# A change to a kernel

A Trainium2 kernel in Tile. Each change is traced through the code before it is run; then its result is given, and at the end why.

## The inputs

From the reference program:

~~~python
kernel_name = 'mk_gnn_preln_d1_gnn_r8_fca230'
_drawn_inputs = setup_inputs
def setup_inputs(seed: int=0):
    np.random.seed(seed)
    _w = jnp.asarray
    def _rec_inputs():
        import jax
        import jax.numpy as jnp
        _gk = jax.random.key(seed)
        x = -0.000202 + 1 * jax.random.normal(jax.random.fold_in(_gk, 1), (6250, 64), jnp.float32)
        _s = jax.random.randint(jax.random.fold_in(_gk, 2), (100000,), 0, 6250, jnp.int32)
        _d = jax.random.randint(jax.random.fold_in(_gk, 3), (100000,), 0, 6250, jnp.int32)
        _loop = jnp.arange(6250, dtype=jnp.int32)
        src = jnp.concatenate([_s, _d, _loop])
        dst = jnp.concatenate([_d, _s, _loop])
        _o = jnp.argsort(dst, stable=True)
        src = src[_o]
        dst = dst[_o]
        edge_attr_64 = -5.16925e-05 + 1.00005 * jax.random.normal(jax.random.fold_in(_gk, 11), (206250, 64), jnp.float32)
        return (x, src, dst, edge_attr_64)
    x, src, dst, edge_attr_64 = _rec_inputs()
    def _L0_gnn_setup():
        import jax, jax.numpy as jnp
        import numpy as np
        N_NODES = 12500
        N_EDGES = 200000
        D = 64
        key = jax.random.key(seed)
        ks = jax.random.split(key, 7)
        x = jax.random.normal(ks[0], (N_NODES, D), dtype=jnp.float32)
        edge_index = jax.random.randint(ks[1], (2, N_EDGES), 0, N_NODES, dtype=jnp.int64)
        edge_attr = jax.random.normal(ks[2], (N_EDGES, D), dtype=jnp.float32)
        s = 1.0 / np.sqrt(D)
        W1 = jax.random.normal(ks[3], (D, D), dtype=jnp.float32) * s
        b1 = jnp.zeros((D,), dtype=jnp.float32)
        W2 = jax.random.normal(ks[4], (D, D), dtype=jnp.float32) * s
        b2 = jnp.zeros((D,), dtype=jnp.float32)
        return {'x': x, 'edge_index': edge_index, 'edge_attr': edge_attr, 'W1': W1, 'b1': b1, 'W2': W2, 'b2': b2}
    _L0_gnn_all = _L0_gnn_setup()
    _L0_gnn_in = {k: v for k, v in _L0_gnn_all.items() if k in ('W1', 'b1', 'W2', 'b2')}
    del _L0_gnn_all
    return {'x': x, 'src': src, 'dst': dst, 'edge_attr_64': edge_attr_64, 'L0_gnn_W1': _L0_gnn_in['W1'], 'L0_gnn_b1': _L0_gnn_in['b1'], 'L0_gnn_W2': _L0_gnn_in['W2'], 'L0_gnn_b2': _L0_gnn_in['b2']}
def setup_inputs(seed=0):
    import zlib
    import numpy as np
    out = dict(_drawn_inputs(seed))
    spreads = {'L0_gnn_b1': (0.0, 0.8), 'L0_gnn_b2': (0.0, 0.8)}
    factors = {}
    for name, (base, spread) in spreads.items():
        noise = np.random.default_rng([zlib.crc32(name.encode()), seed]).standard_normal(out[name].shape)
        drawn = base * np.exp(spread * noise) if base else spread * noise
        out[name] = jnp.asarray(drawn.astype(out[name].dtype))
    for name, factor in factors.items():
        out[name] = (out[name] * factor).astype(out[name].dtype)
    return out
~~~

## The kernel

This version passes the check below.

~~~python
from contextlib import ExitStack
import concourse.bass as bass
import concourse.tile as tile
from concourse import mybir
from concourse.bass import ds
from concourse.masks import make_identity
from concourse._compat import with_exitstack
F32 = mybir.dt.float32
I32 = mybir.dt.int32
I16 = mybir.dt.int16
BF16 = mybir.dt.bfloat16
F16 = mybir.dt.float16
AF = mybir.ActivationFunctionType
ALU = mybir.AluOpType
AX = mybir.AxisListType
DVE = mybir.EngineType.DVE
N, E, D = 6250, 206250, 64
P = 128
G = 6
GE = P * G
NG = E // GE
TE = E - NG * GE
TP, TG = 71, 6
assert TP * TG == TE
TJ = 3
TD = TJ * P - (TE - P)
C = NG * G
CT = TJ + 1
CP = C + G
W = 32
WB = 512
R = 4
NB = N // (P * R)
TN = N - NB * P * R
EPS = 1e-5
LOOK = 12
AHEAD = 9
LAG = 2
AB = 4
RV = 16
H = 3
PP, RR = 112, 56
NP = PP * RR
assert (PP - 1) * RR < N <= NP
LASTR = N - (PP - 1) * RR
PARTS, BB = 28, 2
assert PARTS * BB == RR
S = 32
Q = PARTS * S // P
XC = 14
RAW = 5
F0 = RAW
KS = (NG + 1 - F0) // 2
assert F0 + 2 * KS == NG + 1
SETS = 3
assert KS % SETS == 0
NCH = KS // SETS
CC = SETS * 2 * H
ROUND = 1.5 * 2 ** 23
BIAS, STEP = 4096, 512
CHECKS = [NG // 4, NG // 2, 3 * NG // 4, NG - 6]
READY = [min(NG, -(-E * P * R * (c + 1) // (N * GE)) + 1) for c in range(NB)]
@with_exitstack
def kernel_body(
    ctx: ExitStack,
    tc: tile.TileContext,
    x: bass.AP,
    src_main: bass.AP,
    src_tail: bass.AP,
    dst_main: bass.AP,
    dst_tail: bass.AP,
    edge_attr: bass.AP,
    w1: bass.AP,
    b1: bass.AP,
    w2: bass.AP,
    b2: bass.AP,
    out: bass.AP,
):
    nc = tc.nc
    ctx.enter_context(tc.manual_schedule())
    const = ctx.enter_context(tc.tile_pool(name="const", bufs=1))
    edge = ctx.enter_context(tc.tile_pool(name="edge", bufs=LOOK))
    work = ctx.enter_context(tc.tile_pool(name="work", bufs=2))
    rank = ctx.enter_context(tc.tile_pool(name="rank", bufs=2))
    dram = ctx.enter_context(tc.tile_pool(name="dram", bufs=1, space=bass.MemoryType.DRAM))
    psum = ctx.enter_context(tc.tile_pool(name="psum", bufs=2, space=bass.MemoryType.PSUM))
    src_sb = const.tile([P, CP], I32, name="src_sb")
    dst_sb = const.tile([P, CP], I32, name="dst_sb")
    FIRST = (F0 + 2 * 2 * SETS) * G
    nc.sync.dma_start(out=src_sb[:, :FIRST], in_=src_main[:, :FIRST])
    ln_stack = ExitStack()
    lnp = ln_stack.enter_context(tc.tile_pool(name="ln", bufs=2))
    x_sb = lnp.tile([PP, RR, D], F32, name="x_sb", bufs=1)
    eps_sb = const.tile([P, 1], F32, name="eps_sb")
    nc.vector.memset(eps_sb, EPS)
    low = PP // 32 * 32
    nc.vector.memset(x_sb[low:PP, LASTR:].rearrange("p r d -> p (r d)"), 0.0)
    for r in range(0, RR, XC):
        nc.sync.dma_start(
            out=x_sb[:PP - 1, r:r + XC].rearrange("p r d -> p (r d)"),
            in_=x[:(PP - 1) * RR, :].rearrange("(p r) d -> p r d", r=RR)[:, r:r + XC].rearrange("p r d -> p (r d)"),
        )
        if r == 0:
            nc.sync.dma_start(out=x_sb[PP - 1:, :LASTR].rearrange("p r d -> p (r d)"),
                              in_=x[(PP - 1) * RR:, :].rearrange("(p r) d -> p (r d)", r=LASTR))
    nc.scalar.dma_start(out=src_sb[:, FIRST:C], in_=src_main[:, FIRST:])
    warm = const.tile([P, 1], F32, name="warm")
    nc.scalar.activation(warm, eps_sb, AF.Sqrt)
    def tail_load(t_sb, tail):
        flat = tail.rearrange("p j -> (p j)")
        nc.scalar.dma_start(out=t_sb[:, CP - CT:CP - 1], in_=flat[:TJ * P].rearrange("(p j) -> p j", j=TJ))
        nc.scalar.dma_start(out=t_sb[:, CP - 1:], in_=flat[TE - P:].rearrange("(p j) -> p j", j=1))
    nc.vector.memset(src_sb[:, C:CP - CT], 0.0)
    nc.vector.memset(dst_sb[:, C:CP - CT], 0.0)
    tail_load(src_sb, src_tail)
    nc.scalar.dma_start(out=dst_sb[:, :C], in_=dst_main)
    tail_load(dst_sb, dst_tail)
    w1_sb = const.tile([P, D], F32, name="w1_sb")
    w2_sb = const.tile([D, D], F32, name="w2_sb")
    b1_sb = const.tile([D, 1], F32, name="b1_sb")
    b2_sb = const.tile([P, D], F32, name="b2_sb")
    ident = lnp.tile([P, P], F32, name="ident", bufs=1)
    make_identity(nc, ident)
    slots = const.tile([P, WB], F32, name="slots")
    nc.gpsimd.iota(slots, pattern=[[1, WB]], base=1, channel_multiplier=0,
                   allow_small_or_imprecise_dtypes=True)
    ones = const.tile([P, P], F32, name="ones")
    nc.vector.memset(ones, 1.0)
    from0 = const.tile([P, S], F32, name="from0")
    nc.gpsimd.iota(from0, pattern=[[1, S]], base=0, channel_multiplier=0, allow_small_or_imprecise_dtypes=True)
    ident_b = const.tile([P, P], BF16, name="ident_b")
    nc.vector.tensor_copy(ident_b, ident)
    ones_b = const.tile([P, P], BF16, name="ones_b")
    nc.vector.memset(ones_b, 1.0)
    upper = const.tile([P, P], BF16, name="upper")
    nc.gpsimd.affine_select(out=upper, in_=ones_b, compare_op=ALU.is_gt, fill=0.0, base=0,
                            pattern=[[1, P]], channel_multiplier=-1)
    ids = const.tile([P, Q], F32, name="ids")
    for j in range(P // S):
        nc.gpsimd.iota(ids[j * S:(j + 1) * S], pattern=[[STEP * (P // S), Q]], base=BIAS + STEP * j,
                       channel_multiplier=1, allow_small_or_imprecise_dtypes=True)
    nodes_of = const.tile([P, BB], F32, name="nodes_of")
    nc.gpsimd.iota(nodes_of, pattern=[[PP, BB]], base=1, channel_multiplier=1, allow_small_or_imprecise_dtypes=True)
    hp = const.tile([PP, RR, 3, D], BF16, name="hp")
    h_rows = dram.tile([NP, D], F32, name="h_rows")
    z = const.tile([P, N + W], F32, name="z")
    nc.vector.memset(z[D:], 0.0)
    nc.vector.memset(z[:D, N:], 0.0)
    def attr_load(ea, g):
        if g < NG:
            nc.sync.dma_start(out=ea.rearrange("p j d -> p (j d)"),
                              in_=edge_attr[g * GE:(g + 1) * GE, :].rearrange("(p j) d -> p (j d)", j=G))
        else:
            nc.sync.dma_start(out=ea[:, G - CT:G - 1].rearrange("p j d -> p (j d)"),
                              in_=edge_attr[C * P:(C + TJ) * P, :].rearrange("(p j) d -> p (j d)", j=TJ))
            nc.sync.dma_start(out=ea[:, G - 1, :], in_=edge_attr[E - P:, :])
    def gather(xg, idx, n, rows):
        for j in range(n):
            nc.gpsimd.indirect_dma_start(
                out=xg[:, j, :], out_offset=None, in_=rows[:, :],
                in_offset=bass.IndirectOffsetOnAxis(ap=idx[:, j:j + 1], axis=0))
    def first_col(g):
        return 0 if g < NG else G - CT
    def pool_cols(g):
        return G - H if g >= F0 else G
    def load(g):
        ea = edge.tile([P, G, D], F32, name="ea")
        attr_load(ea, g)
        lo, hi = first_col(g), pool_cols(g)
        if g < RAW:
            xg = lnp.tile([P, G, D], F32, name="xr", bufs=RAW)
        else:
            xg = edge.tile([P, G - H, D], F32, name="xg")
        gather(xg[:, lo:], src_sb[:, g * G + lo:g * G + hi], hi - lo, x if g < RAW else h_rows)
        return ea, xg
    def cols_of(g):
        return slice(g * G + first_col(g), (g + 1) * G)
    loaded = [load(g) for g in range(RAW)]
    part = const.tile([P, NCH, CC], BF16, name="part")
    node = const.tile([P, NCH, CC], BF16, name="node")
    code = const.tile([P, NCH, CC], F32, name="code")
    of_part = const.tile([P, PARTS], F32, name="of_part")
    nc.vector.tensor_copy(of_part, from0[:, :PARTS])
    def of_sets(t_sb, c0, c1):
        g0, g1 = F0 + c0 * 2 * SETS, F0 + c1 * 2 * SETS
        return t_sb[:, g0 * G:g1 * G].rearrange("p (g j) -> p g j", j=G)[:, :, G - H:]
    def places(c0, c1):
        n = c1 - c0
        src = of_sets(src_sb, c0, c1)
        at = lambda t: t.rearrange("p c (g j) -> p (c g) j", j=H)
        row = lnp.tile([P, n, CC], F32, name="row", bufs=1)
        off = lnp.tile([P, n, CC], F32, name="off", bufs=1)
        second = lnp.tile([P, n, CC], F32, name="second", bufs=1)
        nc.vector.tensor_scalar(at(row), src, 1.0 / RR, 0.5 / RR - 0.5, op0=ALU.mult, op1=ALU.add)
        nc.vector.tensor_scalar(row, row, ROUND, ROUND - 1.0, op0=ALU.add, op1=ALU.subtract)
        nc.vector.scalar_tensor_tensor(at(off), at(row), float(-RR), src, op0=ALU.mult, op1=ALU.add)
        nc.vector.tensor_scalar(second, off, float(PARTS - RR), None, op0=ALU.is_ge)
        nc.vector.scalar_tensor_tensor(off, second, float(-PARTS), off, op0=ALU.mult, op1=ALU.add)
        nc.vector.scalar_tensor_tensor(node[:, c0:c1], second, float(PP), row, op0=ALU.mult, op1=ALU.add)
        nc.vector.tensor_scalar(part[:, c0:c1], off, float(RR), None, op0=ALU.add)
        nc.vector.tensor_scalar(code[:, c0:c1], off, float(STEP), float(BIAS + STEP * RR), op0=ALU.mult, op1=ALU.add)
    spot_rows = dram.tile([NCH * CC, P], BF16, name="spot_rows")
    ats, counts, marks, holds, ranks, spot_i = {}, {}, {}, {}, {}, {}
    def rank_at(c):
        ats[c] = rank.tile([P, CC, PARTS], BF16, name="at")
        nc.vector.tensor_tensor(ats[c], part[:, c].unsqueeze(2).to_broadcast([P, CC, PARTS]),
                                of_part.unsqueeze(1).to_broadcast([P, CC, PARTS]), ALU.is_equal)
    def rank_count(c):
        before = psum.tile([P, 2 * SETS, H, PARTS], F32, name="rows", bufs=2)
        at = ats[c].rearrange("p (g j) m -> p g j m", j=H)
        nc.tensor.matmul(before, upper, at, start=True, stop=False)
        for d in range(1, H):
            nc.tensor.matmul(before[:, :, d:], ones_b, at[:, :, :H - d], start=False, stop=(d == H - 1))
        counts[c] = before.rearrange("p g j m -> p (g j) m")
    def rank_of(c):
        mine = rank.tile([P, CC, PARTS], F16, name="mine", bufs=1)
        nc.vector.tensor_tensor(mine, counts.pop(c), ats[c], ALU.mult)
        ranks[c] = rank.tile([P, CC], F32, name="rank_of")
        nc.vector.tensor_reduce(ranks[c], mine, AX.X, ALU.add)
        spot_i[c] = rank.tile([P, CC], I16, name="spot_i")
        nc.vector.tensor_tensor(spot_i[c], ranks[c], code[:, c], ALU.add)
    def rank_marks(c):
        marks[c] = rank.tile([P, CC, PARTS], BF16, name="marks")
        nc.vector.tensor_tensor(marks[c], ats.pop(c), node[:, c].unsqueeze(2).to_broadcast([P, CC, PARTS]), ALU.mult)
    def rank_holds(c):
        holds[c] = rank.tile([P, CC, S], BF16, name="holds")
        nc.vector.tensor_tensor(holds[c], ranks[c].unsqueeze(2).to_broadcast([P, CC, S]),
                                from0.unsqueeze(1).to_broadcast([P, CC, S]), ALU.is_equal)
    def rank_fits(c):
        mine = of_sets(slot, c, c + 1)
        nc.vector.scalar_tensor_tensor(mine, ranks.pop(c).rearrange("p (g j) -> p g j", j=H), float(S), mine,
                                       op0=ALU.is_lt, op1=ALU.mult)
    def rank_turn(c):
        turned = psum.tile([CC, P], BF16, name="rows", bufs=2)
        nc.tensor.transpose(turned, spot_i.pop(c).bitcast(BF16), ident_b)
        sp = rank.tile([CC, P], BF16, name="sp")
        nc.scalar.copy(sp, turned)
        nc.sync.dma_start(out=spot_rows[c * CC:(c + 1) * CC, :], in_=sp)
    lines = {}
    def source(c):
        ps = psum.tile([PARTS, 2 * SETS, S], F32, name="rows", bufs=2)
        mk, oh = marks.pop(c), holds.pop(c)
        for i in range(2 * SETS):
            for t in range(H):
                nc.tensor.matmul(ps[:, i], mk[:, i * H + t, :], oh[:, i * H + t, :], start=(t == 0), stop=(t == H - 1))
        col = rank.tile([PARTS, 2 * SETS * S], I16, name="source")
        nc.scalar.copy(col, ps.rearrange("m i s -> m (i s)"))
        lines[c] = dram.tile([SETS, PARTS, 2 * S], I16, name="source_row", bufs=3)
        nc.sync.dma_start(out=lines[c].rearrange("k m s -> m k s"), in_=col.rearrange("m (k s) -> m k s", k=SETS))
    def ln_head(r):
        n = XC
        xv = x_sb[:, r:r + n]
        s = lnp.tile([PP, n], F32, name="ln_s")
        nc.vector.tensor_reduce(s, xv, AX.X, ALU.add)
        nc.vector.tensor_scalar_mul(s, s, 1.0 / D)
        nc.vector.tensor_tensor(xv, xv, s.unsqueeze(2).to_broadcast([PP, n, D]), ALU.subtract)
        sq = lnp.tile([PP, n, D], F32, name="ln_sq")
        nc.scalar.activation(sq, xv, AF.Square)
        return r, sq
    def ln_rows(r, sq):
        n = XC
        h = x_sb[:, r:r + n]
        v = lnp.tile([PP, n], F32, name="ln_v")
        nc.vector.tensor_reduce(v, sq, AX.X, ALU.add)
        nc.scalar.activation(v, v, AF.Sqrt, bias=eps_sb[:PP], scale=1.0 / D)
        nc.vector.reciprocal(v, v)
        nc.vector.scalar_tensor_tensor(h, h, 0.0, v.unsqueeze(2).to_broadcast([PP, n, D]),
                                       op0=ALU.max, op1=ALU.mult)
        nc.sync.dma_start(
            out=h_rows.rearrange("(p r) d -> p r d", r=RR)[:, r:r + n].rearrange("p r d -> p (r d)"),
            in_=h.rearrange("p r d -> p (r d)"),
        )
        return r, h
    def ln_turn(r, h):
        zv = z[:D, :NP].rearrange("d (p r) -> d p r", r=RR)
        for i in range(0, XC, 4):
            n = min(4, XC - i)
            pt = psum.tile([D, 4, PP], F32, name="rows", bufs=2)
            for u in range(n):
                nc.tensor.transpose(pt[:, u, :], h[:, i + u, :], ident[:PP, :PP])
            nc.scalar.copy(zv[:, :, r + i:r + i + n], pt[:, :n].rearrange("d u p -> d p u"))
    def ln_parts(r, h):
        hv = hp[:, r:r + XC]
        rest = lnp.tile([PP, XC, D], F32, name="rest")
        nc.scalar.copy(hv[:, :, 0], h)
        yield
        nc.vector.tensor_tensor(rest, h, hv[:, :, 0], ALU.subtract)
        nc.scalar.copy(hv[:, :, 1], rest)
        yield
        nc.vector.tensor_tensor(hv[:, :, 2], rest, hv[:, :, 1], ALU.subtract)
    def combine(xg, ea, n):
        nc.vector.tensor_tensor(xg[:, :n], xg[:, :n], ea[:, :n], ALU.add)
        msg = work.tile([P, G, D], F32, name="msg", bufs=3)
        nc.scalar.activation(msg[:, :n], xg[:, :n], AF.Relu)
        return msg
    left = const.tile([P, CP], I16, name="left")
    flag = const.tile([1, 1], I32, name="flag")
    most = const.tile([P, len(CHECKS)], F32, name="most")
    def find_left(i):
        lo = CHECKS[i - 1] * G if i else 0
        hi = CHECKS[i] * G if i + 1 < len(CHECKS) else CP
        lf, sl = left[:, lo:hi], slot[:, lo:hi]
        nc.vector.tensor_scalar(lf, sl, 1.0, None, op0=ALU.is_lt)
        nc.vector.scalar_tensor_tensor(lf, sl, float(W), lf, op0=ALU.is_gt, op1=ALU.add)
        nc.vector.scalar_tensor_tensor(lf, dst_sb[:, lo:hi], 1.0, lf, op0=ALU.add, op1=ALU.mult)
        if hi == CP:
            nc.vector.memset(left[:TD, CP - 1:], 0.0)
        nc.vector.tensor_reduce(most[:, i:i + 1], lf, AX.X, ALU.max)
        if hi < CP:
            return
        nc.vector.tensor_reduce(most[:, :1], most, AX.X, ALU.max)
        pf = psum.tile([P, R * D], F32, name="rows", bufs=2)
        nc.tensor.matmul(pf[0:1, 0:1], most[:, :1], ones[:, 0:1], start=True, stop=True)
        done = const.tile([1, NG + 1], F32, name="done")
        for c in range(-1, NB):
            to = READY[c + 1] + 1 if c + 1 < NB else NG + 1
            fr = READY[c] + 1 if c >= 0 else 0
            if fr < to:
                nc.vector.memset(done[:, fr:to], float(P * R * (c + 1)))
        nc.vector.tensor_tensor(done, base, done, ALU.is_lt)
        late = const.tile([1, 1], F32, name="late")
        nc.vector.tensor_reduce(late, done, AX.X, ALU.max)
        nc.vector.tensor_tensor(flag, late, pf[0:1, 0:1], ALU.add)
    starts = {}
    def window_start(g):
        if g % RV == 0:
            n = min(RV, NG + 1 - g)
            _, vals = nc.values_load_multi_w_load_instructions(
                dst_sb[0:1, g * G:(g + n - 1) * G + 1:G], engines=(DVE,), min_val=0, max_val=N - 1,
                skip_runtime_bounds_check_because="dst holds numbers of nodes")
            for k, v in enumerate(vals):
                starts[g + k] = v
        return starts.pop(g)
    backs, sources, spots, found, picked, halves, picks = {}, {}, {}, {}, {}, {}, {}
    def source_load(k):
        sources[k] = rank.tile([P, PARTS * 2 * S], I16, name="sources")
        nc.sync.dma_start(out=sources[k][:PP], in_=lines[k // SETS][k % SETS].rearrange("(o m) s -> o (m s)", o=1)
                          .to_broadcast([PP, PARTS * 2 * S]))
    def spot_load(k):
        spots[k] = rank.tile([P, 2 * H * P], BF16, name="spots")
        nc.sync.dma_start(out=spots[k], in_=spot_rows[k * 2 * H:(k + 1) * 2 * H, :]
                          .rearrange("(o t) s -> o (t s)", o=1).to_broadcast([P, 2 * H * P]))
    def find(k, b):
        if b == 0:
            found[k] = hot.tile([P, BB, PARTS, 2, S], BF16, name="found")
        nc.vector.tensor_scalar(found[k][:PP, b].rearrange("p m i s -> p (m i s)"), sources[k][:PP],
                                nodes_of[:PP, b:b + 1], None, op0=ALU.is_equal)
        if b == BB - 1:
            sources.pop(k)
    def back(k, q0, q1):
        if q0 == 0:
            backs[k] = hot.tile([P, Q, 2 * H, P], BF16, name="backs")
        for q in range(q0, q1):
            nc.vector.tensor_scalar(backs[k][:, q].rearrange("p t s -> p (t s)"), spots[k].bitcast(I16),
                                    ids[:, q:q + 1], None, op0=ALU.is_equal)
        if q1 == Q:
            spots.pop(k)
    J = P // S
    def slots_of(k, n0):
        ps = psum.tile([P, 2, 3 * D], F32, name="half", bufs=2)
        for u in range(2):
            i, q = divmod(n0 + u, Q)
            for b in range(BB):
                for j in range(J):
                    m = q * J + j
                    nc.tensor.matmul(ps[j * S:(j + 1) * S, u], found[k][:PP, b, m, i, :],
                                     hp[:, b * PARTS + m].rearrange("p t d -> p (t d)"),
                                     start=(b == 0), stop=(b == BB - 1))
        if n0 == 0:
            picked[k] = hot.tile([P, 2 * Q, 3 * D], BF16, name="picked")
        halves[k, n0] = ps
    def slots_out(k, n0):
        nc.scalar.copy(picked[k][:, n0:n0 + 2], halves.pop((k, n0)))
    def pick(g, cols):
        k, i = divmod(g - F0, 2)
        if cols[0] == 0:
            picks[g] = psum.tile([P, H, D], F32, name="pick", bufs=2)
        for u in cols:
            for q in range(Q):
                for t in range(3):
                    nc.tensor.matmul(picks[g][:, u], backs[k][:, q, i * H + u, :],
                                     picked[k][:, i * Q + q, t * D:(t + 1) * D],
                                     start=(q == 0 and t == 0), stop=(q == Q - 1 and t == 2))
    def norm_edges(xg):
        s = work.tile([P, G], F32, name="raw_s")
        nc.vector.tensor_reduce(s, xg, AX.X, ALU.add)
        nc.vector.tensor_scalar_mul(s, s, 1.0 / D)
        nc.vector.tensor_tensor(xg, xg, s.unsqueeze(2).to_broadcast([P, G, D]), ALU.subtract)
        sq = work.tile([P, G, D], F32, name="msg", bufs=3)
        nc.scalar.activation(sq, xg, AF.Square)
        fill()
        v = work.tile([P, G], F32, name="raw_v")
        nc.vector.tensor_reduce(v, sq, AX.X, ALU.add)
        nc.scalar.activation(v, v, AF.Sqrt, bias=eps_sb, scale=1.0 / D)
        fill()
        nc.vector.reciprocal(v, v)
        nc.vector.scalar_tensor_tensor(xg, xg, 0.0, v.unsqueeze(2).to_broadcast([P, G, D]),
                                       op0=ALU.max, op1=ALU.mult)
    aggs, hots, taken, msgs, banks = {}, {}, {}, {}, []
    def sum_into_z(g):
        at = window_start(g)
        nc.vector.tensor_tensor(z[:, ds(at, W)], z[:, ds(at, W)], aggs.pop(g), ALU.add)
    def one_hot(g):
        lo = first_col(g)
        n = G - lo
        oh = work.tile([P, G, W], F32, name="oh")
        nc.vector.tensor_tensor(
            oh[:, lo:], slot[:, cols_of(g)].unsqueeze(2).to_broadcast([P, n, W]),
            slots[:, :W].unsqueeze(1).to_broadcast([P, n, W]), ALU.is_equal)
        hots[g] = oh
    def enter(g):
        if g <= NG and g not in taken:
            taken[g] = loaded[g] if g < RAW else load(g)
    def messages(g):
        lo, m = first_col(g), pool_cols(g)
        ea, xg = taken.pop(g)
        if g < RAW:
            norm_edges(xg)
        nc.vector.tensor_tensor(ea[:, lo:m], ea[:, lo:m], xg[:, lo:m], ALU.add)
        if m < G:
            nc.vector.tensor_tensor(ea[:, m:], ea[:, m:], picks.pop(g), ALU.add)
        msg = work.tile([P, G, D], F32, name="msg", bufs=3)
        nc.scalar.activation(msg[:, lo:], ea[:, lo:], AF.Relu)
        msgs[g] = msg
    def window_sum(g):
        lo, oh, msg = first_col(g), hots.pop(g), msgs.pop(g)
        if g % AB == 0:
            banks.append(psum.tile([P, AB, W], F32, name="agg", bufs=2))
        pa = banks[-1][:, g % AB]
        for j in range(lo, G):
            i = (j - lo) % 2
            nc.tensor.matmul(pa[i * D:(i + 1) * D], msg[:, j, :], oh[:, j, :], start=(j < lo + 2), stop=(j >= G - 2))
        aggs[g] = pa
    xbs = {}
    def old_rows(c):
        n0 = c * P * R
        p, r = (P, R) if c < NB else (TN, 1)
        xb = work.tile([P, R, D], F32, name="xb")
        nc.sync.dma_start(out=xb[:p, :r].rearrange("p r d -> p (r d)"),
                          in_=x[n0:n0 + p * r, :].rearrange("(p r) d -> p (r d)", r=r))
        return xb
    def hidden(c):
        n0 = c * P * R
        p, r = (P, R) if c < NB else (TN, 1)
        p1 = psum.tile([D, P * R], F32, name="rows", bufs=2)
        nc.tensor.matmul(p1[:, :p * r], w1_sb, z[:, n0:n0 + p * r], start=True, stop=True)
        xb = xbs.pop(c) if c in xbs else old_rows(c)
        h1 = work.tile([D, R, P], F32, name="h1")
        nc.scalar.activation(h1[:, :r, :p], p1[:, :p * r].rearrange("d (p r) -> d r p", r=r), AF.Relu, bias=b1_sb)
        return h1, xb
    def result(c, h1, xb):
        n0 = c * P * R
        p, r = (P, R) if c < NB else (TN, 1)
        p2 = psum.tile([P, R * D], F32, name="rows", bufs=2)
        for k in range(r):
            nc.tensor.matmul(p2[:p, k * D:(k + 1) * D], h1[:, k, :p], w2_sb, start=True, stop=True)
        o = work.tile([P, R, D], F32, name="o")
        nc.scalar.copy(o[:p, :r].rearrange("p r d -> p (r d)"), p2[:p, :r * D])
        return o, xb
    def store(c, o, xb):
        n0 = c * P * R
        p, r = (P, R) if c < NB else (TN, 1)
        nc.vector.tensor_tensor(xb[:p, :r], xb[:p, :r], b2_sb[:p].unsqueeze(1).to_broadcast([p, r, D]), ALU.add)
        nc.vector.tensor_tensor(o[:p, :r], o[:p, :r], xb[:p, :r], ALU.add)
        nc.sync.dma_start(out=out[n0:n0 + p * r, :].rearrange("(p r) d -> p (r d)", r=r),
                          in_=o[:p, :r].rearrange("p r d -> p (r d)"))
    hid, res = {}, {}
    def blocks_behind(g):
        for c in sorted(res):
            store(c, *res.pop(c))
        for c in sorted(hid):
            res[c] = result(c, *hid.pop(c))
        for c in range(NB):
            if READY[c] == g:
                hid[c] = hidden(c)
    def chunk(i, then):
        if i % (2 * SETS) == 0 and 0 <= i // (2 * SETS) < NCH:
            then(i // (2 * SETS))
    def is_set(k):
        return 0 <= k < KS
    def half(g):
        k, i = divmod(g - F0, 2)
        first = ((0, 2), (8, 10))[i]
        later = ((4, 6), (12,))[i]
        now = is_set(k + 1)
        enter(g + AHEAD)
        if i == 0:
            if is_set(k + 3):
                source_load(k + 3)
        elif is_set(k + 3):
            spot_load(k + 3)
        if g >= 1:
            window_sum(g - 1)
        if now:
            for n0 in first:
                slots_of(k + 1, n0)
                slots_out(k + 1, n0)
        if g >= LAG:
            sum_into_z(g - LAG)
            blocks_behind(g - LAG)
        messages(g)
        if g < NG:
            pick(g + 1, (0, 1))
        if now:
            for n0 in later:
                slots_of(k + 1, n0)
                slots_out(k + 1, n0)
        if g < NG:
            pick(g + 1, (2,))
        one_hot(g)
        if i == 0:
            if is_set(k + 1):
                back(k + 1, 4, Q)
            if is_set(k + 2):
                find(k + 2, 0)
        else:
            if is_set(k + 2):
                back(k + 2, 0, 4)
                find(k + 2, 1)
        at = g - F0
        chunk(at + 14, rank_at)
        chunk(at + 13, rank_count)
        chunk(at + 12, rank_of)
        chunk(at + 11, rank_marks)
        chunk(at + 11, rank_turn)
        chunk(at + 10, rank_holds)
        chunk(at + 10, rank_fits)
        chunk(at + 9, source)
        if g in CHECKS:
            find_left(CHECKS.index(g))
    def fill():
        while split:
            if next(split[0], True) is None:
                return
            split.pop(0)
    slot = const.tile([P, CP], I16, name="slot")
    base = const.tile([1, NG + 1], F32, name="base")
    def slots_of_edges():
        nc.vector.tensor_copy(dst_sb[0:1, C:C + 1], dst_sb[0:1, CP - CT:CP - CT + 1])
        nc.vector.tensor_copy(base, dst_sb[0:1, 0:C + 1:G])
        pb = psum.tile([P, P * R], F32, name="rows", bufs=2)
        nc.tensor.matmul(pb[:, :NG + 1], ones[0:1, :], base, start=True, stop=True)
        nc.vector.scalar_tensor_tensor(
            slot[:, :C].rearrange("p (g j) -> p g j", j=G),
            dst_sb[:, :C].rearrange("p (g j) -> p g j", j=G), 1.0,
            pb[:, :NG].unsqueeze(2).to_broadcast([P, NG, G]), op0=ALU.add, op1=ALU.subtract)
        nc.vector.scalar_tensor_tensor(
            slot[:, CP - CT:], dst_sb[:, CP - CT:], 1.0,
            pb[:, NG:NG + 1].to_broadcast([P, CT]), op0=ALU.add, op1=ALU.subtract)
        nc.vector.memset(slot[:TD, CP - 1:], 0.0)
        nc.vector.memset(slot[:, C:CP - CT], 1.0)
    heads, rows = [], []
    places(0, 2)
    rank_at(0)
    rank_count(0)
    for r in range(0, RR, XC):
        heads.append(ln_head(r))
        if r == 0:
            rank_of(0)
            rank_marks(0)
            rank_holds(0)
        if len(heads) > 1:
            rows.append(ln_rows(*heads[-2]))
        if r == XC:
            rank_turn(0)
            source(0)
    rows.append(ln_rows(*heads[-1]))
    split = [ln_parts(*r) for r in rows]
    nc.sync.dma_start(out=w1_sb[:D], in_=w1)
    nc.sync.dma_start(out=w1_sb[D:], in_=w1)
    nc.sync.dma_start(out=w2_sb, in_=w2)
    nc.sync.dma_start(out=b1_sb, in_=b1.rearrange("(d o) -> d o", o=1))
    nc.sync.dma_start(out=b2_sb, in_=b2.rearrange("(o d) -> o d", o=1).to_broadcast([P, D]))
    slots_of_edges()
    for r in rows:
        ln_turn(*r)
    rank_fits(0)
    for g in range(AHEAD):
        enter(g)
    places(2, NCH)
    for k in (0, 1):
        source_load(k)
        spot_load(k)
    for g in range(RAW):
        enter(g + AHEAD)
        messages(g)
        one_hot(g)
        if g == 0:
            rank_at(1)
            rank_count(1)
        if g == 1:
            rank_of(1)
            rank_marks(1)
            rank_turn(1)
        if g == 2:
            rank_holds(1)
            rank_fits(1)
            source(1)
        if g == 3:
            rank_at(2)
            rank_count(2)
        if g >= 1:
            window_sum(g - 1)
        if g > LAG:
            sum_into_z(g - LAG - 1)
    sum_into_z(RAW - LAG - 1)
    while split:
        fill()
    ln_stack.close()
    hot = ctx.enter_context(tc.tile_pool(name="hot", bufs=2))
    find(0, 0)
    find(0, 1)
    back(0, 0, Q)
    for n0 in range(0, 2 * Q, 2):
        slots_of(0, n0)
        slots_out(0, n0)
    source_load(2)
    spot_load(2)
    pick(F0, (0, 1, 2))
    find(1, 0)
    find(1, 1)
    back(1, 0, 4)
    for g in range(F0, NG + 1):
        half(g)
    xbs[NB] = old_rows(NB)
    for c in sorted(hid):
        res[c] = result(c, *hid.pop(c))
    window_sum(NG)
    for c in sorted(res):
        store(c, *res.pop(c))
    for g in range(NG + 1 - LAG, NG + 1):
        sum_into_z(g)
    store(NB, *result(NB, *hidden(NB)))
    def all_windows(msg, lf, n):
        for w in range(0, N, WB):
            wn = min(WB, N - w)
            lw = work.tile([P, G], F32, name="lw")
            nc.vector.tensor_scalar(lw[:, :n], lf, float(w), None, op0=ALU.subtract)
            pw = psum.tile([D, WB], F32, name="rows", bufs=2)
            for j in range(n):
                ow = work.tile([P, WB], F32, name="ow")
                nc.vector.tensor_scalar(ow[:, :wn], slots[:, :wn], lw[:, j:j + 1], None, op0=ALU.is_equal)
                nc.tensor.matmul(pw[:, :wn], msg[:, j, :], ow[:, :wn], start=(j == 0), stop=(j == n - 1))
            nc.vector.tensor_tensor(z[:D, w:w + wn], z[:D, w:w + wn], pw[:, :wn], ALU.add)
    any_left = nc.values_load(flag[0:1, 0:1], min_val=0, max_val=P * N)
    with tc.If(any_left > 0):
        with tc.For_i(0, NG, 1) as i:
            idx = work.tile([P, G], I32, name="idx")
            lf = work.tile([P, G], F32, name="lf")
            nc.vector.tensor_copy(idx, src_sb[:, ds(i * G, G)])
            nc.vector.tensor_copy(lf, left[:, ds(i * G, G)])
            ea = edge.tile([P, G, D], F32, name="ea")
            nc.sync.dma_start(out=ea.rearrange("p j d -> p (j d)"),
                              in_=edge_attr[ds(i * GE, GE), :].rearrange("(p j) d -> p (j d)", j=G))
            xa = hot.tile([P, G, D], F32, name="xa")
            gather(xa, idx, G, h_rows)
            all_windows(combine(xa, ea, G), lf, G)
        ea = edge.tile([P, G, D], F32, name="ea")
        attr_load(ea, NG)
        xa = hot.tile([P, G, D], F32, name="xa")
        gather(xa[:, G - CT:], src_sb[:, CP - CT:], CT, h_rows)
        all_windows(combine(xa[:, G - CT:], ea[:, G - CT:], CT), left[:, CP - CT:], CT)
        for c in range(NB + 1):
            store(c, *result(c, *hidden(c)))
_OUTS = [((N, D), 'float32')]
def kernel(x, src, dst, edge_attr_64, L0_gnn_W1, L0_gnn_b1, L0_gnn_W2, L0_gnn_b2):
    import numpy as _np
    import concourse.bacc as _bacc
    import concourse.tile as _tile
    from concourse import mybir as _mybir
    from concourse.bass_utils import run_bass_kernel_spmd as _run
    def groups(a):
        a = _np.asarray(a)
        main = a[:NG * GE].reshape(NG, P, G).transpose(1, 0, 2).reshape(P, NG * G)
        return main, a[NG * GE:].reshape(TP, TG)
    src_main, src_tail = groups(src)
    dst_main, dst_tail = groups(dst)
    ins = {
        "x": x, "src_main": src_main, "src_tail": src_tail, "dst_main": dst_main, "dst_tail": dst_tail,
        "edge_attr": edge_attr_64, "w1": L0_gnn_W1, "b1": L0_gnn_b1, "w2": L0_gnn_W2, "b2": L0_gnn_b2,
    }
    nc = _bacc.Bacc("TRN2", target_bir_lowering=False, num_devices=1)
    arrays, args = {}, []
    for name, a in ins.items():
        a = _np.ascontiguousarray(a)
        arrays[f"in_{name}_dram"] = a
        args.append(nc.dram_tensor(f"in_{name}_dram", a.shape, _mybir.dt.from_np(a.dtype), kind="ExternalInput").ap())
    for i, (shape, dtype) in enumerate(_OUTS):
        dt = _mybir.dt.from_np(_np.dtype(dtype))
        args.append(nc.dram_tensor(f"out_{i}_dram", shape, dt, kind="ExternalOutput").ap())
    with _tile.TileContext(nc) as tc:
        kernel_body(tc, *args)
    r = _run(nc, [arrays], core_ids=[0])
    got = tuple(r.results[0][f"out_{i}_dram"] for i in range(len(_OUTS)))
    return got[0]
~~~

## The check

Each version is built for the chip and then run in the instruction-level simulator with its race detector on. The run must end, and the outputs must be finite and agree with the reference within bounds. A version can fail by a data race, a semaphore race, a deadlock, NaN or inf, wrong values, a read of memory that it has not written, or a refusal by the build. The simulator fills memory that was never written with NaN and refuses most reads of bytes that still belong to an earlier tile. Tile gives a tile its slot at its first write; tiles of one tag take their slots in the order in which the code first writes them, while other ready work may be reordered; a deadlock over slots is found when the kernel is built.

## Change 1, to the kernel above

~~~diff
--- before.py
+++ after.py
@@ -36,7 +36,7 @@
 LOOK = 12
 AHEAD = 9
 LAG = 2
-AB = 4
+AB = 8
 RV = 16
 H = 3
 PP, RR = 112, 56
@@ -373,14 +373,18 @@
         nc.scalar.copy(picked[k][:, n0:n0 + 2], halves.pop((k, n0)))
     def pick(g, cols):
         k, i = divmod(g - F0, 2)
-        if cols[0] == 0:
-            picks[g] = psum.tile([P, H, D], F32, name="pick", bufs=2)
+        ps, lo = picks[g][len(picks[g]) - 2 + (cols[0] > 0)]
         for u in cols:
             for q in range(Q):
-                for t in range(3):
-                    nc.tensor.matmul(picks[g][:, u], backs[k][:, q, i * H + u, :],
-                                     picked[k][:, i * Q + q, t * D:(t + 1) * D],
-                                     start=(q == 0 and t == 0), stop=(q == Q - 1 and t == 2))
+                nc.tensor.matmul(ps[:, u - lo, :3].rearrange("p t d -> p (t d)"), backs[k][:, q, i * H + u, :],
+                                 picked[k][:, i * Q + q], start=(q == 0), stop=(q == Q - 1))
+    def room(g):
+        ea, m = taken[g][0], G - H
+        picks[g] = []
+        for lo, n in ((0, 2), (2, 1)):
+            ps = psum.tile([P, 2, 4, D], F32, name="pick", bufs=3)
+            nc.scalar.copy(ps[:, :n, 3], ea[:, m + lo:m + lo + n])
+            picks[g].append((ps, lo))
     def norm_edges(xg):
         s = work.tile([P, G], F32, name="raw_s")
         nc.vector.tensor_reduce(s, xg, AX.X, ALU.add)
@@ -418,14 +422,15 @@
             norm_edges(xg)
         nc.vector.tensor_tensor(ea[:, lo:m], ea[:, lo:m], xg[:, lo:m], ALU.add)
         if m < G:
-            nc.vector.tensor_tensor(ea[:, m:], ea[:, m:], picks.pop(g), ALU.add)
+            for (ps, lo), n in zip(picks.pop(g), (2, 1)):
+                nc.vector.tensor_reduce(ea[:, m + lo:m + lo + n], ps[:, :n].rearrange("p j t d -> p j d t"), AX.X, ALU.add)
         msg = work.tile([P, G, D], F32, name="msg", bufs=3)
         nc.scalar.activation(msg[:, lo:], ea[:, lo:], AF.Relu)
         msgs[g] = msg
     def window_sum(g):
         lo, oh, msg = first_col(g), hots.pop(g), msgs.pop(g)
         if g % AB == 0:
-            banks.append(psum.tile([P, AB, W], F32, name="agg", bufs=2))
+            banks.append(psum.tile([P, AB, W], F32, name="agg", bufs=1))
         pa = banks[-1][:, g % AB]
         for j in range(lo, G):
             i = (j - lo) % 2
@@ -500,6 +505,7 @@
             blocks_behind(g - LAG)
         messages(g)
         if g < NG:
+            room(g + 1)
             pick(g + 1, (0, 1))
         if now:
             for n0 in later:
@@ -616,7 +622,9 @@
         slots_out(0, n0)
     source_load(2)
     spot_load(2)
-    pick(F0, (0, 1, 2))
+    room(F0)
+    pick(F0, (0, 1))
+    pick(F0, (2,))
     find(1, 0)
     find(1, 1)
     back(1, 0, 4)
~~~

### Trace

1. The hunks in order.
 - `AB` goes from 4 to 8.
 - `pick` no longer allocates. It takes `(ps, lo)` from `picks[g]` and writes 192 columns per matmul.
 - New `room(g)` allocates two `[P, 2, 4, D]` PSUM tiles, tag `pick`, bufs=3, and copies `ea` into plane 3.
 - `messages` replaces one add with two `tensor_reduce` calls from PSUM into `ea[:, m:]`.
 - `window_sum` allocates tag `agg` with bufs=1, shape `[P, 8, W]`.
 - `half` calls `room(g + 1)` before `pick(g + 1, (0, 1))`.
 - The prologue calls `room(F0)` and then `pick` in two parts.

2. PSUM space. `agg` is 8*32*4 = 1024 B, one bank, one slot. `pick` is 2*4*64*4 = 2048 B, exactly one bank, three slots. `rows` is at most 2048 B, two slots. `half` is 2*192*4 = 1536 B, two slots. The sum is 1+3+2+2 = 8 banks, the Trainium skill's count in "PSUM — Partial Sum Buffer". It fits with none spare.

3. Constants. 206250 // 768 gives NG = 268; TE = 426; C = 1608; Q = 28*32/128 = 7. F0 = 5 and KS = (269-5)/2 = 132, so the last half is g = 268.

4. Indexing in `pick`. `len(picks[g])` is 2 after `room`. `cols = (0, 1)` gives index 0, lo = 0, so u-lo is 0 and 1. `cols = (2,)` gives index 1, lo = 2, so u-lo = 0. The prologue call is split to match; the single call over three columns would have indexed 2 in a two-wide tile, and it is gone.

5. Matmul operands. The stationary one is `backs[k][:, q, i*H+u, :]`, `[128, 128]` bf16. The moving one is `picked[k][:, i*Q+q]`, `[128, 192]` bf16. The output `ps[:, u-lo, :3]` flattens to 192 contiguous fp32, inside the bank. Planes t = 0, 1, 2 hold the three bf16 parts, the same parts that the old loop accumulated.

6. Does `start=(q == 0)` spoil plane 3 or the other column? It clears bits over the whole bank in the written quadrants. The u = 0 group runs q = 0..6 and ends before u = 1 starts, so no open group loses its bits. The skill's PSUM page says that only the bits are cleared and unwritten bytes keep their data, so the ACT copy in plane 3 and the sums of u = 0 survive. No matmul addresses plane 3, so the rule that ACT-written seeds are unsafe for accumulation is not engaged.

7. Who writes `ea` before `room` reads it? `taken[g + 1]` is filled by `enter`, nine groups ahead, and is popped only by `messages(g + 1)` in the next half. `room(F0)` needs `taken[5]`, entered by `for g in range(AHEAD)`. For g = 268 the load writes columns 2..4 and 5 on all 128 partitions, while `room` reads 3, 4 and 5. `load` finished its writes to `ea` under the same name, and `messages` changes only `ea[:, lo:m]`, columns below 3, before the reduce. Thus plane 3 is the raw attribute, added exactly once.

8. The reduce. `ps[:, :n]` as `p j d t` is `[128, n, 64, 4]`, t at a 256 B step; X leaves `[128, n, 64]`, matching `ea[:, m+lo:m+lo+n]`. n = 2 then 1 covers columns 3, 4, 5. For lo = 2 only `:1` is read, which is what was copied and multiplied. It has one PSUM input and fp32 throughout. The parts are summed in fp32 in a different order, a rounding-sized difference.

9. Legality of the ACT copy: fp32 SBUF to PSUM, a 4-byte write, `[P, n, 64]` on both sides. PE and ACT share the bank, and PE and DVE do too; Tile orders same-bank pairs inside a tensor, and the tile has a bank to itself.

10. Rotation of `pick`. `room(5)` takes slots 0 and 1. In half(5), `messages(5)` reads both, then `room(6)` takes slot 2 and slot 0. Every reader of the reused slot precedes the new first write: half(6) reads tiles in 2 and 0, then `room(7)` takes 1 and 2. At g = 268 `if g < NG` makes no further room, and both tiles of 268 were read. This closes.

11. Rotation of `agg`, now one slot. `window_sum(8)` is called in half(9) and opens a new tile. In the same half, later in the code, `sum_into_z(g - LAG)` is `sum_into_z(7)`, which reads the old tile. The new tile's first matmul therefore waits for a DVE instruction written after it. Is that a cycle? `sum_into_z(7)` needs the matmuls of `window_sum(7)`, issued in half(8), the start value, and `z`. None of these needs `window_sum(8)`. DVE instructions ahead of it belong to half(8): `sum_into_z(6)`, `messages(8)`, `one_hot(8)`, `back` and `find`. Their PE sources (`pick(8, ...)` and `window_sum(6)`, both of half(7)) precede `window_sum(8)` on PE.

12. Other queues at that point. ACT's `slots_out` calls of half(9) come after PE work blocked behind `window_sum(8)`, but `sum_into_z(7)` needs no ACT result of half(9). ACT work of half(8), including `room(9)` and the relu, needs no work of half(9). The same pattern returns at groups 16, ..., 264. For 264 the half is 265 and the wait is on `sum_into_z(263)`. `window_start` loads on DVE only, when g % 16 == 0. `find_left` at g = 262 puts its matmul on PE before half(265). Bank 264..268 needs no successor, so the tail is free.

13. Does the builder accept this forward wait? Slots go at first write, and other ready work may be reordered, so the DVE add can be placed while the PE matmul waits for its slot. `tc.manual_schedule()` is not defined in the printed lines; a single strict global order would make step 11 a slot deadlock. Per-engine order gives no cycle. This stays the main doubt.

14. Values in `agg`. Each group g writes `pa` for g % 8; `start` clears bits of the bank in its 64 partitions, earlier groups are complete and keep their data, and the two halves i = 0 and 1 lie in different quadrants. `aggs[g]` for 6 and 7 is read from the old tile before its slot changes hands.

15. Weighing. Indices, initialisation, bits, operand rules and the eight banks all close. The riskiest new access is the first matmul of `window_sum(8)` into the only `agg` slot, closed by `nc.vector.tensor_tensor(z[:, ds(at, W)], z[:, ds(at, W)], aggs.pop(g), ALU.add)`, which depends on nothing behind that matmul. The forecast is a pass, with a build-time deadlock as the leading alternative.

Verdict before the run: it passes the check (chance of passing: 69 in 100).

### Result

The version read memory that it had not written, or went out of bounds.

~~~text
RuntimeError: Attempt to read data for sbuf tensor msg_1032 (id: 142) accessed memory that's potentially conflicting with
  - msg_705 (line 427, id: 121)
~~~

## Trying a fix

The message refuses a read of `msg_1032` on bytes still owned by `msg_705`; line 427, the `msg` tile in `messages`, belongs to `msg_705`. The ids lie 21 apart, which fits `messages(3)` and `messages(5)`: counted from the code, 21 SBUF tiles and one turn of the three `msg` slots. The only reader of the latter is `window_sum(5)`, so its relu had likely not written. New on that path is `room(6)`: its ScalarE copies, coded after that relu, gate `pick(6)` on TensorE before `window_sum(5)`, whose own wait for ScalarE can then be left out as already observed. A repair has to stop `pick` depending on those copies; copying after the matmuls keeps plane 3. The single `agg` slot likewise waits on a later line, so `sum_into_z` moves ahead of `window_sum`.

~~~diff
--- before.py
+++ after.py
@@ -379,10 +379,10 @@
                 nc.tensor.matmul(ps[:, u - lo, :3].rearrange("p t d -> p (t d)"), backs[k][:, q, i * H + u, :],
                                  picked[k][:, i * Q + q], start=(q == 0), stop=(q == Q - 1))
+        n, m = len(cols), G - H + lo
+        nc.scalar.copy(ps[:, :n, 3], taken[g][0][:, m:m + n])
     def room(g):
-        ea, m = taken[g][0], G - H
         picks[g] = []
         for lo, n in ((0, 2), (2, 1)):
             ps = psum.tile([P, 2, 4, D], F32, name="pick", bufs=3)
-            nc.scalar.copy(ps[:, :n, 3], ea[:, m + lo:m + lo + n])
             picks[g].append((ps, lo))
     def norm_edges(xg):
@@ -495,4 +495,6 @@
         elif is_set(k + 3):
             spot_load(k + 3)
+        if g >= LAG:
+            sum_into_z(g - LAG)
         if g >= 1:
             window_sum(g - 1)
@@ -502,5 +504,4 @@
                 slots_out(k + 1, n0)
         if g >= LAG:
-            sum_into_z(g - LAG)
             blocks_behind(g - LAG)
         messages(g)
~~~

The first write to a `pick` tile is again a matmul, so TensorE no longer waits for a copy coded after the relu, and `window_sum` keeps its own wait. Plane 3 is filled before the reduce; the eight banks are unchanged. The `agg` slot is freed by an earlier line. ScalarE now waits for each `pick`, without a cycle. The doubt is that the lost ordering is inferred, not shown, by the message. Chance of passing: 50 in 100.

The patched version read memory that it had not written, or went out of bounds.

~~~text
RuntimeError: Attempt to read data for sbuf tensor msg_1032 (id: 142) accessed memory that's potentially conflicting with
  - msg_705 (line 427, id: 121)
~~~

### A second try, on top of the first

The first try's cause was wrong: the same message returns although no `pick` matmul waits for a later copy, so the fault is no lost wait. It is a name. `messages` sets `lo = first_col(g)`, 0 at group 5; the loop `for (ps, lo), n in zip(picks.pop(g), (2, 1))`, which the change added, binds `lo` again and leaves 2. The relu `msg[:, lo:]` then writes columns 2 to 5 only. `window_sum(5)` computes its own `lo`, 0, and reads columns 0 and 1 of `msg_1032`, whose bytes still belong to `msg_705`. Groups below 5 skip the loop; at group 268 `lo` is 2 anyway. The repair must give the loop its own name. `pick` and `room` use `lo` only for the pair's offset. The first patch's moved lines stay.

~~~diff
--- before.py
+++ after.py
@@ -423,6 +423,6 @@
         nc.vector.tensor_tensor(ea[:, lo:m], ea[:, lo:m], xg[:, lo:m], ALU.add)
         if m < G:
-            for (ps, lo), n in zip(picks.pop(g), (2, 1)):
-                nc.vector.tensor_reduce(ea[:, m + lo:m + lo + n], ps[:, :n].rearrange("p j t d -> p j d t"), AX.X, ALU.add)
+            for (ps, at), n in zip(picks.pop(g), (2, 1)):
+                nc.vector.tensor_reduce(ea[:, m + at:m + at + n], ps[:, :n].rearrange("p j t d -> p j d t"), AX.X, ALU.add)
         msg = work.tile([P, G, D], F32, name="msg", bufs=3)
         nc.scalar.activation(msg[:, lo:], ea[:, lo:], AF.Relu)
~~~

With `at` as the loop's name, `lo` stays 0 and the relu writes all six columns that `window_sum` reads. No tile or bank is added. What remains untested is everything after group 5: the first turn of the single `agg` slot at group 8, which now waits only on an earlier line, and the ScalarE copies into plane 3 after their matmuls. Both close in the code, so a pass is expected. Chance of passing: 88 in 100.

The patched version passed the check.

The pass confirms the rename as the cure. The first try's cause was a guess at Tile's left-out wait handling; its moves without the rename failed with the same message, and no chip was tried. The moves change the order in the code: each copy follows its matmuls instead of leading them, and `window_sum(g - 1)` follows `sum_into_z(g - LAG)` instead of leading it. The forecast that TensorE "no longer waits for a copy coded after the relu" holds only for the relu just before a `pick`: a reused `pick` slot still waits for the copy into its earlier tile, which can be coded after an earlier group's relu.

## Why change 1 failed

The rule is Python scoping: a loop target inside a function is an ordinary local and keeps its last value. The kernel before the change had no loop there, so `lo` kept `first_col(g)`.

The fault would be real on a chip: the code would sum stale data in columns 0 and 1 of groups 5 to 267, giving wrong values (not run).

The trace in hindsight. Step 8 is where it went wrong. It unrolled the reduce with "For lo = 2 only `:1` is read" but did not carry that `lo` to the next use, `msg[:, lo:]`. Step 1 had not listed the rebinding either. Setting the loop beside `lo, m = first_col(g), pool_cols(g)` and following g = 5 into `for j in range(lo, G)` shows the two unwritten columns.

Step 15's claim that initialisation closes is therefore false. Step 7 examined who writes `ea`, but no step examined who writes `msg`.

Steps 11 to 13 spent their care on the `agg` slot. The simulator was reached, so the build found no deadlock there, and the doubt of step 13 did not come true. The failing runs stopped at a read of group 5's messages, before `window_sum(8)`, and the patched version puts `sum_into_z(7)` first. So no run shows the forward wait of step 11 at work.

To carry over. When a change adds a Python loop inside a function, compare its target names with the locals used after it, and carry the last bound value into the later slices and their readers.
